# A change to a kernel

A Trainium2 kernel in raw Bass. Each change is traced through the code before it is run; then its result is given, and at the end why.

## The inputs

From the reference program:

~~~python
kernel_name = 'mk_audio_tower_d1_tok_audfeat512_r4_2a58a2'
~~~

The reference program's inputs, by name, type and shape:

~~~text
x: float32 [128, 750, 32]
L0_tok_W: float32 [512, 128]
L0_tok_b: float32 [128]
L0_attn_Wq: float32 [8, 128, 64]
L0_attn_Wk: float32 [8, 128, 64]
L0_attn_Wv: float32 [8, 128, 128]
L0_attn_Wlt: float32 [1024, 128]
L0_ffn_Wr: float32 [128, 8]
L0_ffn_br: float32 [8]
L0_ffn_W1: float32 [8, 128, 512]
L0_ffn_b1: float32 [8, 512]
L0_ffn_W2: float32 [8, 512, 128]
L0_ffn_b2: float32 [8, 128]
~~~

## The kernel

This version passes the check below. Parts that the changes do not touch are left out, as marked.

~~~python
from contextlib import ExitStack
import concourse.bass as bass
from concourse import mybir
ALU = mybir.AluOpType
ACT = mybir.ActivationFunctionType
F32 = mybir.dt.float32
F32R = mybir.dt.float32r
I32 = mybir.dt.int32
AX_X = mybir.AxisListType.X
P = 128
B, L, FEAT = 128, 750, 32
PATCH, STRIDE = 16, 8
S = (L - PATCH) // STRIDE + 1
D = 128
H, E = 8, 64
NE, FF = 8, 512
FC = FF // P
EPS = 1e-5
T = B * S
ROW = STRIDE * FEAT
NROW = S + 1
KC = ROW // P
GB = 4
NG = B // GB
GT = GB * S
HH = H // 2
UN = 2 * GB
LAG_T, LAG_M, LAG_V = 2, 3, 7
CT = 512
NCH = T // CT
RT = CT // P
NT = T // P
AC = H * D // P
# ... lines 34 to 39 left out
RING = 8
LAG_H, LAG_R, LAG_Y = 1, 2, 3
# ... lines 42 to 44 left out
def at_least(eng, sem, value):
    if isinstance(value, int) and value <= 0:
        return
    eng.wait_ge(sem, value)
def back(g, k, lag):
    k -= lag
    while k < 0:
        g, k = g - 1, k + UN
    return g, k
def exists(g):
    return not isinstance(g, int) or 0 <= g < NG
def build(nc, x, tok_w, tok_b, wq, wk, wv, wlt, wr, br, w1, b1, w2, b2, out):
# ... lines 57 to 63 left out
    with ExitStack() as ctx, nc.allow_non_contiguous_dma("biases once"):
        def sb(name, shape, dt=F32, stack=ctx):
            return stack.enter_context(nc.sbuf_tensor(name, shape, dt))
        def sem(name):
            return ctx.enter_context(nc.semaphore(name))
        ident = sb("ident", [P, P])
        center = sb("center", [P, P])
        average = sb("average", [P, P])
        ones = sb("ones", [P, P])
        before = sb("before", [P, P])
        wlt_h = sb("wlt_h", [P, AC, D], F32R)
# ... lines 75 to 80 stand in the diff
        before_r = sb("before_r", [P, P], F32R)
        ones_r = sb("ones_r", [P, P], F32R)
        power = sb("power", [P, GB])
# ... lines 84 to 95 stand in the diff
        xT = sb("xT", [P, KC, GB, NROW], stack=first)
        hT = sb("hT", [D, GT], stack=first)
        sqA = sb("sqA", [D, GT], stack=first)
        hcA = sb("hcA", [D, GT], stack=first)
        varA = sb("varA", [S, GB], stack=first)
        rstdA = sb("rstdA", [S, GB], stack=first)
        diag = sb("diag", [S, GB, S], stack=first)
# ... lines 103 to 109 stand in the diff
        expo = sb("expo", [S, 2, HH, S], stack=first)
# ... lines 111 to 120 stand in the diff
        padi = sb("padi", [1, NE], I32)
        whosei = sb("whosei", [1, TILES + 12], I32)
# ... lines 123 to 130 stand in the diff
        sqB = sb("sqB", [D, CT], stack=second)
        hcB = sb("hcB", [D, CT], stack=second)
        varB = sb("varB", [P, RT], stack=second)
        rstdB = sb("rstdB", [P, 2, RT], stack=second)
        lg = sb("lg", [P, RT, NE], stack=second)
        eq = sb("eq", [P, RT, NE], stack=second)
        key = sb("key", [P, RT, NE], stack=second)
        one1 = sb("one1", [P, RT, NE], stack=second)
        one2 = sb("one2", [P, RT, NE], stack=second)
        mask = sb("mask", [P, RT, NE], F32R, stack=second)
        place = sb("place", [P, RT, NE], stack=second)
        top = sb("top", [P, 8, RT], stack=second)
# ... lines 143 to 171 left out
        bank = [ctx.enter_context(nc.psum_tensor(f"bank{i}", [P, 512], F32)) for i in range(8)]
        front_ps, score_ps, probT_ps, mix_ps, val_ps = bank[0:2], bank[2:4], bank[4:6], bank[6], bank[7]
        turn_ps, proj_ps, tok_ps, res_ps, count_ps, hc_ps, var_ps = bank[0:2], bank[2], bank[3], bank[4], bank[5], bank[6], bank[7]
        xt_ps, hid_ps, back_ps, y_ps = bank[0], bank[1:3], bank[3:5], bank[5:7]
        ws_small, ws_tok, ws_qk, ws_v, ws_lt, ws_1, ws_2 = (sem(n) for n in (
            "ws_small", "ws_tok", "ws_qk", "ws_v", "ws_lt", "ws_1", "ws_2"))
        cs = sem("cs")
        qkT_done, qkT_kept, pair_done, pair_kept = (sem(n) for n in ("qkT_done", "qkT_kept", "pair_done", "pair_kept"))
        split_lt, split_12, split_b2, b2_moved = (sem(n) for n in ("split_lt", "split_12", "split_b2", "b2_moved"))
        x_in = [sem("x_in0"), sem("x_in1")]
# ... lines 182 to 194 stand in the diff
            "aT_done", "aTh_kept", "aTl_kept", "proj_done", "h1_kept"))
        hc2_done, sq2_kept, hcs2_kept, var2_done, var2_kept, rstd2_kept = (sem(n) for n in (
            "hc2_done", "sq2_kept", "hcs2_kept", "var2_done", "var2_kept", "rstd2_kept"))
        lg_done, route, mask_kept, gap_kept, gapexp_kept, count_done, posi_kept = (sem(n) for n in (
            "lg_done", "route", "mask_kept", "gap_kept", "gapexp_kept", "count_done", "posi_kept"))
        tok_done, trow1_kept, trow2_kept, res_done, res_kept, goal_kept = (sem(n) for n in (
            "tok_done", "trow1_kept", "trow2_kept", "res_done", "res_kept", "goal_kept"))
        scattered = [sem("scattered0"), sem("scattered1")]
        passed = sem("passed")
        table, pads_in, b1_in = sem("table"), sem("pads_in"), sem("b1_in")
        tile_in = [sem(f"tile_in{i}") for i in range(RING)]
        xt_done, xh_kept, xl_kept, goal_read = (sem(n) for n in ("xt_done", "xh_kept", "xl_kept", "goal_read"))
        hid_done, pre_kept, back_done, hidh_kept, hidl_kept, y_done, y_kept = (sem(n) for n in (
            "hid_done", "pre_kept", "back_done", "hidh_kept", "hidl_kept", "y_done", "y_kept"))
        y_out = [sem(f"y_out{i}") for i in range(4)]
# ... lines 210 to 215 stand in the diff
            mm(dst, wh, vh, start=start, stop=False)
            mm(dst, wh, vl, start=False, stop=False)
            return mm(dst, wl, vh, start=False, stop=stop)
# ... lines 219 to 252 left out
        def tile_experts(eng, i):
            sl = slice(RING * i, RING * i + 12) if isinstance(i, int) else bass.ds(RING * i, 12)
# ... lines 255 to 264 left out
        def first_part_over(eng):
            eng.wait_ge(h_out, 16 * NG)
            for half in (0, 1):
                eng.wait_ge(val_out[half], 16 * NG)
        @block.sync
        def _(sp):
# ... lines 271 to 277 stand in the diff
                    src = x_rows[g * GB:(g + 1) * GB, 0:NROW * ROW]
                else:
                    src = x_rows[bass.ds(g * GB, GB), 0:NROW * ROW]
                sp.dma_start(xin[:, q], src.rearrange("b (r c) -> r b c", c=ROW)).then_inc(x_in[q], 16)
            def store_h(g):
                at_least(sp, h_kept, g + 1)
                dst = h_dram[:, g * GT:(g + 1) * GT] if isinstance(g, int) else h_dram[:, bass.ds(g * GT, GT)]
                sp.dma_start(dst, hT[:]).then_inc(h_out, 16)
# ... lines 286 to 288 left out
            def step(g, k, i, q):
# ... lines 290 to 294 left out
                gv, h = back(g, k, LAG_V)
                if h % HH == HH - 1 and exists(gv):
                    half = h // HH
                    at_least(sp, val_kept, H * gv + h + 1)
                    dst = ax_in[gv * GB:(gv + 1) * GB] if isinstance(gv, int) else ax_in[bass.ds(gv * GB, GB)]
# ... lines 300 to 306 stand in the diff
                if isinstance(c, int):
# ... lines 308 to 316 stand in the diff
                    load_a(c + 2, i + 1, q)
            steps_second(sp, chunk)
            sp.wait_ge(table, 1)
            sp.dma_start(b1b[:], b1.rearrange("e f -> (e f)").partition_broadcast(P)).then_inc(b1_in, 16)
            sp.wait_ge(pads_in, 16 * (NE + SPARE))
            for half in (0, 1):
                sp.wait_ge(scattered[half], 16 * 2 * RT * ((NCH + 1 - half) // 2))
# ... lines 324 to 331 left out
            def rows(ap, c, first):
                sl = slice(first + c * CT, first + (c + 1) * CT) if isinstance(c, int) else bass.ds(c * CT + first, CT)
# ... lines 334 to 341 left out
        def _(pool):
# ... lines 343 to 357 left out
                                     base=0, pattern=[[-1, P]], channel_multiplier=1))
            const(pool.affine_select(out=before[:], in_=before[:], compare_op=ALU.is_gt, fill=0.0, base=0,
                                     pattern=[[1, P]], channel_multiplier=-1))
# ... lines 361 to 369 stand in the diff
                pool.tensor_tensor(low, src, high.bitcast(F32), ALU.subtract).then_inc(split_12, 1)
            def scale_prob(g, k):
                n = UN * g + k
# ... lines 373 to 375 left out
                nc.gpsimd.tensor_tensor(prob[:, k % 2], expo[:, k % 2],
                                        inv[:, k % 2].unsqueeze(2).to_broadcast([S, HH, S]), ALU.mult).then_inc(prob_kept, 1)
            def root(g):
                at_least(pool, var_kept, g + 1)
                at_least(pool, diag_kept, g)
                nc.gpsimd.tensor_tensor(rstdA[:], varA[:], power[0:S, :], ALU.pow).then_inc(rstd_kept, 1)
            def low_xn(g, q):
                at_least(pool, xnh_kept, g + 1)
                at_least(pool, z_done, H * g)
# ... lines 385 to 391 stand in the diff
                if exists(g):
# ... lines 393 to 418 stand in the diff
                ins.then_inc(goal_kept, 1)
                pool.wait_ge(goal_kept, laid[0])
            lay(pool.iota(base[:], pattern=[[ROOM, NE]], base=0, channel_multiplier=0,
# ... lines 422 to 447 left out
            def scatter(c, q, choice):
                if choice == 0:
                    pool_waits((goal_kept, LAID + 2 * c + 2), (trow1_kept, c + 1), (posi_kept, c + 1))
                else:
                    pool_waits((trow2_kept, c + 1))
                for r in range(RT):
                    pool.indirect_dma_start(
                        out=sorted_dram, out_offset=bass.IndirectOffsetOnAxis(ap=posi[:, q, choice, r:r + 1], axis=0),
# ... lines 456 to 467 stand in the diff
            pool.wait_ge(table, 1)
            for half in (0, 1):
                pool.wait_ge(scattered[half], 16 * 2 * RT * ((NCH + 1 - half) // 2))
# ... lines 471 to 474 left out
            def tile(n, i, q):
# ... lines 476 to 480 left out
                if is_tile(m):
                    qm = (q - LAG_Y - 1) % RING
# ... lines 483 to 488 left out
        def _(act):
            A = nc.scalar.activation
            act.dma_start(tokb[:], tok_b.rearrange("(d o) -> d o", o=1)).then_inc(ws_small, 16)
            act.dma_start(wrs[:], wr).then_inc(ws_small, 16)
            act.dma_start(brs[:], br.partition_broadcast(P)).then_inc(ws_small, 16)
            act.dma_start(b2raw[:], b2.rearrange("(o e) d -> o (e d)", o=1)).then_inc(ws_small, 16)
# ... lines 495 to 502 stand in the diff
                A(xT[:, c], front_ps[c][:, 0:GB * NROW].rearrange("p (b r) -> p b r", b=GB), ACT.Copy).then_inc(xT_kept, 1)
            def keep_h(g):
                at_least(act, h_done, g + 1)
                at_least(act, hc_done, g)
                at_least(act, h_out, 16 * g)
                A(hT[:], front_ps[0][:, 0:GT], ACT.Identity, bias=tokb[:]).then_inc(h_kept, 1)
            def keep_sq(g):
                at_least(act, hc_done, g + 1)
                at_least(act, var_done, g)
                A(sqA[:], front_ps[1][:, 0:GT], ACT.Square).then_inc(sq_kept, 1)
            def keep_hc(g):
                at_least(act, xnT_kept, g)
                A(hcA[:], front_ps[1][:, 0:GT], ACT.Copy).then_inc(hcs_kept, 1)
            def keep_xnh(g, q):
                at_least(act, xnT_kept, g + 1)
# ... lines 518 to 529 stand in the diff
                    for c in range(KC):
                        keep_xT(g + 1, c)
                if k == 1 and more:
                    keep_h(g + 1)
                gv, h = back(g, k, LAG_V)
                if exists(gv):
                    a = H * gv + h
                    half = h // HH
# ... lines 538 to 540 left out
                    A(val[:, half, :, h % HH, :], val_ps[:, 0:GT].rearrange("f (b i) -> f b i", b=GB),
                      ACT.Copy).then_inc(val_kept, 1)
                if exists(g):
                    n = UN * g + k
                    at_least(act, cent_kept, n + 1)
                    at_least(act, prob_kept, n - 1)
                    A(expo[:, k % 2], cent[:, k % 2], ACT.Exp, scale=1.0 / E).then_inc(exp_kept, 1)
# ... lines 548 to 570 stand in the diff
                m = AC * c + j
                at_least(act, aT_done, m + 1)
                at_least(act, proj_done, m - 1)
                A(aT_h[:, j % 2], turn_ps[j % 2][:], ACT.Copy).then_inc(aTh_kept, 1)
            def keep_sq2(c):
                at_least(act, hc2_done, c + 1)
                at_least(act, var2_done, c)
                A(sqB[:], hc_ps[:], ACT.Square).then_inc(sq2_kept, 1)
# ... lines 579 to 616 left out
            def send(c, i, q):
                at_least(act, sum2_kept, c + 1)
                sl = slice(c * CT, (c + 1) * CT) if isinstance(c, int) else bass.ds(c * CT, CT)
                act.dma_start(out[sl, :].rearrange("(r p) d -> p r d", p=P), osb[:, q]).then_inc(out_sent[q], 16)
            blocks(act, NCH, FIN, send)
            for q in range(FIN):
                act.wait_ge(out_sent[q], 16 * ((NCH - q + FIN - 1) // FIN))
# ... lines 624 to 642 stand in the diff
            for j in range(2):
                dve.wait_ge(pair_done, j + 1)
                src = bank[4 + j][:].rearrange("p (h d) -> p h d", h=4)
                V.tensor_copy(pair_h[:, 4 * j:4 * j + 4], src).then_inc(qkT_kept, 1)
                dve.wait_ge(qkT_kept, 5 + j)
                ins = V.tensor_tensor(pair_l[:, 4 * j:4 * j + 4], src, pair_h[:, 4 * j:4 * j + 4].bitcast(F32),
                                      ALU.subtract)
            ins.then_inc(pair_kept, 1)
# ... lines 651 to 654 left out
            def keep_diag(g):
                at_least(dve, rstd_kept, g + 1)
                at_least(dve, spread_done, g)
                V.tensor_tensor(diag[:], ident[0:S, 0:S].unsqueeze(1).to_broadcast([S, GB, S]),
                                rstdA[:].unsqueeze(2).to_broadcast([S, GB, S]), ALU.mult).then_inc(diag_kept, 1)
            def keep_xnT(g, q):
                at_least(dve, spread_done, g + 1)
# ... lines 662 to 683 stand in the diff
                    sc = score_ps[k % 2][0:S, 0:GT].rearrange("i (h j) -> i h j", h=HH)
                    at_least(dve, score_done, n + 1)
                    V.tensor_reduce(peak[:, k % 2], sc, AX_X, ALU.max).then_inc(peak_kept, 1)
                    at_least(dve, peak_kept, n + 1)
                    at_least(dve, exp_kept, n - 1)
                    V.tensor_tensor(cent[:, k % 2], sc, peak[:, k % 2].unsqueeze(2).to_broadcast([S, HH, S]),
                                    ALU.subtract).then_inc(cent_kept, 1)
                if exists(g + 1):
# ... lines 692 to 706 stand in the diff
                    if k == 3:
                        keep_xnT(g + 1, 1 - q)
            steps_first(dve, step)
            first_part_over(dve)
            def keep_aTl(c, j):
                at_least(dve, aTh_kept, AC * c + j + 1)
                at_least(dve, proj_done, AC * c + j - 1)
                V.tensor_tensor(aT_l[:, j % 2], turn_ps[j % 2][:], aT_h[:, j % 2].bitcast(F32),
                                ALU.subtract).then_inc(aTl_kept, 1)
            def keep_h1(c, i, q):
                at_least(dve, proj_done, AC * (c + 1))
                if isinstance(c, int):
                    dve.wait_ge(a_in[q], 32 * (c // 2 + 1))
# ... lines 720 to 726 stand in the diff
                V.tensor_scalar(varB[:], var_ps[:, 0:RT], EPS, None, ALU.add).then_inc(var2_kept, 1)
            def keep_trow(c, q):
                at_least(dve, tok_done, c + 1)
# ... lines 730 to 732 left out
                V.tensor_tensor(trow[:, q, 0, :, 0:D], tok_ps[:].rearrange("p (r d) -> p r d", r=RT),
                                rstdB[:, q].unsqueeze(2).to_broadcast([P, RT, D]), ALU.mult).then_inc(trow1_kept, 1)
            NR = 23
            step_no = [0]
            wide = lambda a: a.unsqueeze(2).to_broadcast([P, RT, NE])
            def link(c, ins):
# ... lines 739 to 760 stand in the diff
                at_least(dve, gapexp_kept, c + 1)
                link(c, V.tensor_scalar(top[:, 6], top[:, 3], 1.0, None, ALU.add))
                link(c, V.reciprocal(top[:, 7], top[:, 6]))
                link(c, V.tensor_tensor(top[:, 6], top[:, 7], top[:, 3], ALU.mult))
                dst = wtab[:, :, c * RT:(c + 1) * RT] if isinstance(c, int) else wtab[:, :, bass.ds(c * RT, RT)]
                link(c, V.tensor_copy(dst, top[:, 6:8]))
            def rows_of(c, q):
                at_least(dve, count_done, c + 1)
                dve.wait_ge(goal_kept, SETUP)
                link(c, V.tensor_tensor(place[:], count_ps[:, 64:64 + RT * NE].rearrange("p (r e) -> p r e", r=RT),
                                        base[:].unsqueeze(1).to_broadcast([P, RT, NE]), ALU.add))
                link(c, V.tensor_tensor(base[:], count_ps[:, 128:128 + NE], base[:], ALU.add))
                link(c, V.tensor_tensor(one2[:], one2[:], place[:], ALU.mult))
                link(c, V.tensor_reduce(posf[:, 0], one2[:], AX_X, ALU.add))
                link(c, V.tensor_tensor(one1[:], one1[:], place[:], ALU.mult))
                V.tensor_reduce(posf[:, 1], one1[:], AX_X, ALU.add).then_inc(route, 1)
                assert step_no[0] + 1 == NR, step_no
                at_least(dve, scattered[q], 16 * 2 * RT * (c // 2) if isinstance(c, int) else 8 * 2 * RT * (c - q))
                at_least(dve, route, NR * c + NR)
# ... lines 780 to 800 stand in the diff
                ins.then_inc(route, 1)
                dve.wait_ge(route, NR * NCH + done[0])
            then(V.tensor_copy(padi[:], base[0:1, :]))
            then(V.tensor_tensor(held[:], base[0:1, :], ebase[0:1, :], ALU.subtract))
# ... lines 805 to 855 left out
            def total_of(c, i, q):
                at_least(dve, y_in[q], 32 * (i + 1))
                at_least(dve, out_sent[q], 16 * i)
                for choice, kept in ((0, sum1_kept), (1, sum2_kept)):
                    if choice == 1:
                        at_least(dve, sum1_kept, c + 1)
                    for r in range(RT):
# ... lines 863 to 867 left out
                        ins = V.scalar_tensor_tensor(osb[:, q, r], yin[:, q, choice, r], w, res if choice == 0 else osb[:, q, r],
# ... lines 869 to 873 left out
        def _(pe):
            pe.wait_ge(cs, 9)
            pe.wait_ge(ws_qk, 32)
            for j in range(4):
                for m in range(4):
                    o = (4 * j + m) * E
                    ins = nc.tensor.transpose(bank[j][0:E, m * D:(m + 1) * D], raw[:, o:o + E], ident[:])
                ins.then_inc(qkT_done, 1)
            pe.wait_ge(qkT_kept, 4)
            for j in range(2):
                for m in range(4):
                    h = 4 * j + m
                    qT = raw[0:E, 2048 + h * D:2048 + (h + 1) * D]
                    kT = raw[0:E, 2048 + (H + h) * D:2048 + (H + h + 1) * D]
                    ins = mm(bank[4 + j][:, m * D:(m + 1) * D], qT, kT, start=True, stop=True)
# ... lines 889 to 895 stand in the diff
                    at_least(pe, x_in[q], 16 * (i + 1))
                for b in range(GB):
                    ins = nc.tensor.transpose(front_ps[c][:, b * NROW:(b + 1) * NROW],
                                              xin[:, q, b, c * P:(c + 1) * P], ident[0:NROW, 0:NROW])
                ins.then_inc(xT_done, 1)
            def embed(g):
                at_least(pe, xT_kept, KC * (g + 1))
                n = 0
                for late in (0, 1):
                    for c in range(KC):
                        ins = mm(front_ps[0][:, 0:GT], tokw[:, late * KC + c], xT[:, c, :, late:late + S],
# ... lines 907 to 912 left out
            def variance(g):
                at_least(pe, sq_kept, g + 1)
                for b in range(GB):
                    ins = mm(front_ps[0][0:S, b:b + 1], sqA[:, b * S:(b + 1) * S], average[:, 0:1], start=True, stop=True)
# ... lines 917 to 920 left out
            def turn_xn(g, q):
                at_least(pe, xnT_kept, g + 1)
                for b in range(GB):
                    ins = nc.tensor.transpose(front_ps[1][0:S, b * D:(b + 1) * D], xnT[:, q, b * S:(b + 1) * S], ident[:])
                ins.then_inc(xn_done, 1)
            def make_z(g, h):
                if h == 0:
# ... lines 928 to 934 stand in the diff
                      True, True).then_inc(z_done, 1)
            for c in range(KC):
                turn_x(0, c, 0, 0)
# ... lines 938 to 944 left out
            def step(g, k, i, q):
                more = exists(g + 1)
                if exists(g):
                    n = UN * g + k
                    half, b = k // GB, k % GB
# ... lines 950 to 953 left out
                if more:
# ... lines 955 to 960 left out
                    if k == 4:
                        turn_xn(g + 1, 1 - q)
                    for h in {5: (1,), 6: (3,), 7: (6,)}.get(k, ()):
# ... lines 964 to 972 stand in the diff
                    if k == 1:
                        centre(g + 1)
                    if k == 3:
                        spread(g + 1)
                    for h in {4: (0,), 5: (2,), 6: (4, 5), 7: (7,)}.get(k, ()):
                        make_z(g + 1, h)
                gt, kt = back(g, k, LAG_T)
# ... lines 980 to 986 stand in the diff
                gm, km = back(g, k, LAG_M)
# ... lines 988 to 1001 stand in the diff
                m = AC * c + j
                if j == 0:
                    if isinstance(c, int):
                        pe.wait_ge(a_in[q], 32 * (c // 2 + 1))
                    else:
# ... lines 1007 to 1013 stand in the diff
                if j == 0:
                    at_least(pe, h1_kept, c)
                at_least(pe, aTh_kept, m + 1)
                at_least(pe, aTl_kept, m + 1)
                three(proj_ps[:], wlt_h[:, j], wlt_l[:, j], aT_h[:, j % 2], aT_l[:, j % 2],
                      j == 0, j == AC - 1).then_inc(proj_done, 1)
# ... lines 1020 to 1023 left out
            def variance2(c):
                at_least(pe, sq2_kept, c + 1)
                at_least(pe, var2_kept, c)
                for r in range(RT):
                    ins = mm(var_ps[:, r:r + 1], sqB[:, r * P:(r + 1) * P], average[:, 0:1], start=True, stop=True)
                ins.then_inc(var2_done, 1)
            def logits(c):
                at_least(pe, hcs2_kept, c + 1)
                at_least(pe, posi_kept, c)
                for r in range(RT):
                    ins = mm(count_ps[:, r * NE:(r + 1) * NE], hcB[:, r * P:(r + 1) * P], wrs[:], start=True, stop=True)
# ... lines 1035 to 1045 left out
            def count(c):
# ... lines 1047 to 1052 left out
                for r in range(RT):
                    ins = mm(count_ps[:, 128:128 + NE], ones_r[:], mask[:, r], start=r == 0, stop=r == RT - 1)
# ... lines 1055 to 1060 left out
            def chunk(c, i, q, more):
                for j in range(AC + 1):
# ... lines 1063 to 1073 left out
                        project(c + 1, j - 1)
                    if j == 2:
                        turn_res(c, q)
                    if j == 4:
# ... lines 1078 to 1083 stand in the diff
            experts = {}
            def tile(n, i, q):
                if q == 0:
# ... lines 1087 to 1142 left out
~~~

## The check

Each version is built for the chip and then run in the instruction-level simulator with its race detector on. The run must end, and the outputs must be finite and agree with the reference within bounds. A version can fail by a data race, a semaphore race, a deadlock, NaN or inf, wrong values, a read of memory that it has not written, or a refusal by the build. The simulator fills memory that was never written with NaN and refuses most reads of bytes that still belong to an earlier tile. The race detector takes semaphore waits and drains, with what follows from them, as order. Queue order serves between TensorE's matmuls and transposes, except in the row-tile case below; on another engine it does not order a compute instruction's write after an earlier compute instruction's read, whatever the distance. It also counts as data races, when nothing orders them, two engines on one PSUM bank and 32-partition quadrant, reads included; two matmuls from different row tiles of one tiling mode into one bank and quadrant; and two Pool instructions in which different Q7 cores both read or both write the same 16 partitions, the cores being counted from each operand's start partition. A wait on an engine's compute instruction covers its earlier compute instructions. Most reads of SBUF or PSUM bytes last written under another tensor's name are refused, padding included.

## Change 1, to the kernel above

~~~diff
--- before.py
+++ after.py
@@ -75,6 +75,9 @@
         wlt_l = sb("wlt_l", [P, AC, D], F32R)
         w1_h = sb("w1_h", [D, NE * FF], F32R)
         w1_l = sb("w1_l", [D, NE * FF], F32R)
+        loading = ExitStack()
+        w2raw = sb("w2raw", [P, NE * FC, 2, D], stack=loading)
+        loading.close()
         w2s = sb("w2s", [P, NE * FC, 2, D], F32R)
         wrs = sb("wrs", [D, NE])
         brs = sb("brs", [P, NE])
@@ -84,12 +87,16 @@
         ones2 = sb("ones2", [2, P], F32R)
         b2s = sb("b2s", [2, NE * D], F32R)
         rank = sb("rank", [P, RT, NE])
+        arow0 = sb("arow0", [P, RT, H * D])
+        raw = arow0[:].rearrange("p r n -> p (r n)")
+        hch0 = sb("hch0", [D, CT])
         first = ExitStack()
         tokw = sb("tokw", [P, 2 * KC, D], stack=first)
         tokb = sb("tokb", [D, 1], stack=first)
         pair_h = sb("pair_h", [D, H, D], F32R, stack=first)
         pair_l = sb("pair_l", [D, H, D], F32R, stack=first)
-        wvs = sb("wvs", [D, H, D], stack=first)
+        wv_h = sb("wv_h", [D, H, D], F32R, stack=first)
+        wv_l = sb("wv_l", [D, H, D], F32R, stack=first)
         b2raw = sb("b2raw", [1, NE * D], stack=first)
         b2_l = sb("b2_l", [1, NE * D], F32R, stack=first)
         xin = sb("xin", [NROW, 2, GB, ROW], stack=first)
@@ -103,7 +110,8 @@
         xnT = sb("xnT", [D, 2, GT], stack=first)
         xn_h = sb("xn_h", [D, GT], F32R, stack=first)
         xn_l = sb("xn_l", [D, GT], F32R, stack=first)
-        xn = sb("xn", [S, 2, GB, D], stack=first)
+        xtok_h = sb("xtok_h", [S, 2, GB, D], F32R, stack=first)
+        xtok_l = sb("xtok_l", [S, 2, GB, D], F32R, stack=first)
         z = sb("z", [D, 2, GB, H, S], stack=first)
         peak = sb("peak", [S, 2, HH], stack=first)
         cent = sb("cent", [S, 2, HH, S], stack=first)
@@ -111,10 +119,13 @@
         total = sb("total", [S, 2, HH], stack=first)
         inv = sb("inv", [S, 2, HH], stack=first)
         prob = sb("prob", [S, 2, HH, S], stack=first)
-        probT = sb("probT", [S, 2, HH, S], stack=first)
-        mix = sb("mix", [D, H, GB, S], stack=first)
+        probT_h = sb("probT_h", [S, 2, HH, S], F32R, stack=first)
+        probT_l = sb("probT_l", [S, 2, HH, S], F32R, stack=first)
+        mix_room = w2s[:].rearrange("p a h d -> p (a h d)")
+        mix_h, mix_l = (mix_room[:, j * H * GT:(j + 1) * H * GT].rearrange("d (h b i) -> d h b i", h=H, b=GB)
+                        for j in (0, 1))
         val = sb("val", [D, 2, GB, HH, S], stack=first)
-        raw = sb("raw", [P, 4096], stack=first)
+        wv_raw = val[:].rearrange("d a b h i -> d (a b h i)")[:, 0:H * D].rearrange("d (h f) -> d h f", h=H)
         first.close()
         h1tok = sb("h1tok", [P, NT, D])
         wtab = sb("wtab", [P, 2, NT])
@@ -123,8 +134,8 @@
         wherei = sb("wherei", [1, TILES], I32)
         goals = sb("goals", [P, RING], I32)
         second = ExitStack()
-        arow = sb("arow", [P, 2, RT, H * D], stack=second)
-        hch = sb("hch", [D, 2, CT], stack=second)
+        arow = [arow0, sb("arow1", [P, RT, H * D], stack=second)]
+        hch = [hch0, sb("hch1", [D, CT], stack=second)]
         aT_h = sb("aT_h", [P, 2, CT], F32R, stack=second)
         aT_l = sb("aT_l", [P, 2, CT], F32R, stack=second)
         h1 = sb("h1", [D, 2, CT], stack=second)
@@ -182,13 +193,15 @@
         xT_done, xT_kept, h_done, h_kept, h_out = (sem(n) for n in ("xT_done", "xT_kept", "h_done", "h_kept", "h_out"))
         hc_done, sq_kept, hcs_kept, var_done, var_kept, rstd_kept, diag_kept, spread_done = (sem(n) for n in (
             "hc_done", "sq_kept", "hcs_kept", "var_done", "var_kept", "rstd_kept", "diag_kept", "spread_done"))
-        xnT_kept, xnh_kept, xnl_kept, xn_done, xn_kept = (sem(n) for n in (
-            "xnT_kept", "xnh_kept", "xnl_kept", "xn_done", "xn_kept"))
+        xnT_kept, xnh_kept, xnl_kept, xn_done, xtokh_kept, xtokl_kept = (sem(n) for n in (
+            "xnT_kept", "xnh_kept", "xnl_kept", "xn_done", "xtokh_kept", "xtokl_kept"))
         z_done, z_kept = sem("z_done"), sem("z_kept")
         score_done, peak_kept, cent_kept, exp_kept, total_kept, inv_kept = (sem(n) for n in (
             "score_done", "peak_kept", "cent_kept", "exp_kept", "total_kept", "inv_kept"))
-        prob_kept, probT_done, probT_kept = sem("prob_kept"), sem("probT_done"), sem("probT_kept")
-        mix_done, mix_kept, val_done, val_kept = (sem(n) for n in ("mix_done", "mix_kept", "val_done", "val_kept"))
+        prob_kept, probT_done, probTh_kept, probTl_kept = (sem(n) for n in (
+            "prob_kept", "probT_done", "probTh_kept", "probTl_kept"))
+        mix_done, mixh_kept, mixl_kept, val_done, val_kept = (sem(n) for n in (
+            "mix_done", "mixh_kept", "mixl_kept", "val_done", "val_kept"))
         val_out = [sem("val_out0"), sem("val_out1")]
         a_in = [sem("a_in0"), sem("a_in1")]
         aT_done, aTh_kept, aTl_kept, proj_done, h1_kept = (sem(n) for n in (
@@ -210,6 +223,7 @@
         y_in = [sem(f"y_in{i}") for i in range(FIN)]
         sum1_kept, sum2_kept = sem("sum1_kept"), sem("sum2_kept")
         out_sent = [sem(f"out_sent{i}") for i in range(FIN)]
+        Z_AT = {4: (0,), 5: (1, 2), 6: (3, 4, 5), 7: (6, 7)}
         block = ctx.enter_context(nc.Block())
         mm = nc.tensor.matmul
         def three(dst, wh, wl, vh, vl, start, stop):
@@ -271,7 +285,7 @@
             sp.dma_start(tokw[:], tok_w.rearrange("(c p) d -> p c d", p=P)).then_inc(ws_tok, 16)
             sp.dma_start(raw[:, 0:H * E], wq.rearrange("h d e -> d h e")).then_inc(ws_qk, 16)
             sp.dma_start(raw[:, H * E:2 * H * E], wk.rearrange("h d e -> d h e")).then_inc(ws_qk, 16)
-            sp.dma_start(wvs[:], wv.rearrange("h d f -> d h f")).then_inc(ws_v, 16)
+            sp.dma_start(wv_raw, wv.rearrange("h d f -> d h f")).then_inc(ws_v, 16)
             def load_x(g, i, q):
                 at_least(sp, xT_done, KC * (g - 1))
                 if isinstance(g, int):
@@ -300,7 +314,6 @@
                     sp.dma_start(dst[:, :, half * HH:(half + 1) * HH, :].rearrange("b f h i -> f b (h i)"),
                                  val[:, half].rearrange("f b h i -> f b (h i)")).then_inc(val_out[half], 16)
             steps_first(sp, step)
-            first_part_over(sp)
             def load_a(c, i, q):
                 at_least(sp, aT_done, AC * (c - 1))
                 at_least(sp, h1_kept, c - 1)
@@ -308,9 +321,13 @@
                     rows, cols = ax_rows[c * CT:(c + 1) * CT, :], h_dram[:, c * CT:(c + 1) * CT]
                 else:
                     rows, cols = ax_rows[bass.ds(c * CT, CT), :], h_dram[:, bass.ds(c * CT, CT)]
-                sp.dma_start(arow[:, q], rows.rearrange("(r p) n -> p r n", p=P)).then_inc(a_in[q], 16)
-                sp.dma_start(hch[:, q], cols).then_inc(a_in[q], 16)
+                sp.dma_start(arow[q][:], rows.rearrange("(r p) n -> p r n", p=P)).then_inc(a_in[q], 16)
+                sp.dma_start(hch[q][:], cols).then_inc(a_in[q], 16)
+            sp.wait_ge(split_12, 8)
+            for half in (0, 1):
+                sp.wait_ge(val_out[half], 16 * (CT // GT + 1))
             load_a(0, 0, 0)
+            first_part_over(sp)
             load_a(1, 0, 1)
             def chunk(c, i, q, more):
                 if not isinstance(c, int) or c + 2 < NCH:
@@ -361,9 +378,6 @@
             assert count[0] == 9
             for e in range(NE):
                 const(pool.memset(rank[:, :, e:e + 1], float(NE - e)))
-            pool.wait_ge(pair_kept, 1)
-            pool.wait_ge(split_lt, 2)
-            pool.dma_start(raw[:], w1.rearrange("e d f -> d e f")).then_inc(ws_1, 16)
             def split(src, high, low, n):
                 pool.tensor_copy(high, src).then_inc(split_12, 1)
                 pool.wait_ge(split_12, n)
@@ -385,7 +399,9 @@
                 nc.gpsimd.tensor_tensor(xn_l[:], xnT[:, q], xn_h[:].bitcast(F32), ALU.subtract).then_inc(xnl_kept, 1)
             root(0)
             low_xn(0, 0)
-            state = {"w": 0}
+            pool.wait_ge(pair_kept, 1)
+            pool.wait_ge(split_lt, 2)
+            pool.dma_start(raw, w1.rearrange("e d f -> d e f")).then_inc(ws_1, 16)
             def step(g, k, i, q):
                 if k == 2 and exists(g + 1):
                     root(g + 1)
@@ -393,26 +409,15 @@
                     scale_prob(g, k)
                 if k == 3 and exists(g + 1):
                     low_xn(g + 1, 1 - q)
-                if isinstance(g, int) and g in (0, 1) and k in (1, 3, 5, 7):
+                if isinstance(g, int) and g == 0 and k in (1, 3, 5, 7):
                     j = (k - 1) // 2
                     sl = slice(j * 1024, (j + 1) * 1024)
-                    src = raw[:, sl]
-                    if g == 0:
-                        if k == 1:
-                            pool.wait_ge(ws_1, 16)
-                        hi, lo = w1_h[:, sl], w1_l[:, sl]
-                    else:
-                        if k == 1:
-                            pool.wait_ge(ws_2, 16)
-                        hi, lo = w2s[:, 8 * j:8 * j + 8, 0], w2s[:, 8 * j:8 * j + 8, 1]
-                        src = src.rearrange("p (a d) -> p a d", d=D)
-                    state["w"] += 2
-                    split(src, hi, lo, state["w"] - 1)
-                    if g == 0 and k == 7:
-                        pool.wait_ge(split_12, state["w"])
-                        pool.dma_start(raw[:], w2.rearrange("e (c p) d -> p (e c) d", p=P)).then_inc(ws_2, 16)
+                    if k == 1:
+                        pool.wait_ge(ws_1, 16)
+                    split(raw[:, sl], w1_h[:, sl], w1_l[:, sl], 2 * j + 1)
             steps_first(pool, step)
             first_part_over(pool)
+            pool.dma_start(w2raw[:, :, 1], w2.rearrange("e (c p) d -> p (e c) d", p=P)).then_inc(ws_2, 16)
             laid = [0]
             def lay(ins):
                 laid[0] += 1
@@ -456,12 +461,17 @@
                         in_=trow[:, q, choice, r], in_offset=None).then_inc(scattered[q], 16)
             def chunk(c, i, q, more):
                 after_first = not isinstance(c, int) or c > 0
-                if after_first:
-                    scatter(c - 1, 1 - q, 0)
                 root2(c, q)
                 if after_first:
-                    scatter(c - 1, 1 - q, 1)
+                    for choice in (0, 1):
+                        scatter(c - 1, 1 - q, choice)
                 set_goals(c, q)
+                if isinstance(c, int) and c in (1, 2):
+                    if c == 1:
+                        pool.wait_ge(ws_2, 16)
+                    for j in (2 * c - 2, 2 * c - 1):
+                        a = slice(8 * j, 8 * j + 8)
+                        split(w2raw[:, a, 1], w2s[:, a, 0], w2s[:, a, 1], 8 + 2 * j + 1)
             steps_second(pool, chunk)
             for choice in (0, 1):
                 scatter(NCH - 1, (NCH - 1) % 2, choice)
@@ -495,8 +505,6 @@
             act.dma_start(raw[:, 2 * H * E:2 * H * E + AC * D], wlt.rearrange("(c p) d -> p c d", p=P)).then_inc(ws_lt, 16)
             act.wait_ge(ws_small, 4 * 16)
             act.wait_ge(cs, 9)
-            act.wait_ge(split_b2, 2)
-            act.dma_start(b2s[1:2, :].bitcast(F32), b2_l[:].bitcast(F32)).then_inc(b2_moved, 16)
             def keep_xT(g, c):
                 at_least(act, xT_done, KC * g + c + 1)
                 at_least(act, h_done, g)
@@ -518,12 +526,26 @@
                 at_least(act, z_done, H * g)
                 at_least(act, xnl_kept, g)
                 A(xn_h[:], xnT[:, q], ACT.Copy).then_inc(xnh_kept, 1)
+            def keep_xtokh(g, q):
+                at_least(act, xn_done, g + 1)
+                at_least(act, mix_done, UN * (g - 1))
+                A(xtok_h[:, q], front_ps[1][0:S, :].rearrange("t (b d) -> t b d", b=GB), ACT.Copy).then_inc(xtokh_kept, 1)
+            def keep_z(g, h, q):
+                at_least(act, z_done, H * g + h + 1)
+                at_least(act, score_done, UN * (g - 1))
+                A(z[:, q, :, h, :], front_ps[h % 2][:, 0:GT].rearrange("d (b j) -> d b j", b=GB),
+                  ACT.Copy).then_inc(z_kept, 1)
             for c in range(KC):
                 keep_xT(0, c)
             keep_h(0)
             keep_sq(0)
             keep_hc(0)
             keep_xnh(0, 0)
+            keep_xtokh(0, 0)
+            for h in range(H):
+                keep_z(0, h, 0)
+            act.wait_ge(split_b2, 2)
+            act.dma_start(b2s[1:2, :].bitcast(F32), b2_l[:].bitcast(F32)).then_inc(b2_moved, 16)
             def step(g, k, i, q):
                 more = exists(g + 1)
                 if k == 0 and more:
@@ -548,23 +570,28 @@
                 if k == 1 and more:
                     keep_sq(g + 1)
                     keep_hc(g + 1)
-                if k == 3 and more:
-                    keep_xnh(g + 1, 1 - q)
+                if k == 4 and more:
+                    keep_xtokh(g + 1, 1 - q)
+                if more:
+                    for h in Z_AT.get(k, ()):
+                        keep_z(g + 1, h, 1 - q)
                 gt, kt = back(g, k, LAG_T)
                 if exists(gt):
                     n = UN * gt + kt
                     at_least(act, probT_done, n + 1)
                     at_least(act, mix_done, n - 1)
-                    A(probT[:, kt % 2], probT_ps[kt % 2][0:S, 0:GT].rearrange("j (h i) -> j h i", h=HH),
-                      ACT.Copy).then_inc(probT_kept, 1)
+                    A(probT_h[:, kt % 2], probT_ps[kt % 2][0:S, 0:GT].rearrange("j (h i) -> j h i", h=HH),
+                      ACT.Copy).then_inc(probTh_kept, 1)
                 gm, km = back(g, k, LAG_M)
                 if exists(gm):
                     n = UN * gm + km
                     half, b = km // GB, km % GB
                     at_least(act, mix_done, n + 1)
                     at_least(act, val_done, H * gm + HH * half - HH)
-                    A(mix[:, half * HH:(half + 1) * HH, b, :],
-                      mix_ps[:, 0:GT].rearrange("d (h i) -> d h i", h=HH), ACT.Copy).then_inc(mix_kept, 1)
+                    A(mix_h[:, half * HH:(half + 1) * HH, b, :],
+                      mix_ps[:, 0:GT].rearrange("d (h i) -> d h i", h=HH), ACT.Copy).then_inc(mixh_kept, 1)
+                if k == 3 and more:
+                    keep_xnh(g + 1, 1 - q)
             steps_first(act, step)
             first_part_over(act)
             def keep_aTh(c, j):
@@ -624,19 +651,7 @@
         @block.vector
         def _(dve):
             V = nc.vector
-            dve.wait_ge(ws_small, 4 * 16)
-            V.tensor_copy(b2s[0:1, :], b2raw[:]).then_inc(split_b2, 1)
-            dve.wait_ge(split_b2, 1)
-            V.tensor_tensor(b2_l[:], b2raw[:], b2s[0:1, :].bitcast(F32), ALU.subtract).then_inc(split_b2, 1)
             dve.wait_ge(cs, 9)
-            V.tensor_copy(ones2[:], ones[0:2, :]).then_inc(split_b2, 1)
-            V.tensor_copy(ones_r[:], ones[:]).then_inc(split_b2, 1)
-            V.tensor_copy(before_r[:], before[:]).then_inc(split_b2, 1)
-            dve.wait_ge(ws_lt, 16)
-            lt = raw[:, 2 * H * E:2 * H * E + AC * D].rearrange("p (c d) -> p c d", c=AC)
-            V.tensor_copy(wlt_h[:], lt).then_inc(split_lt, 1)
-            dve.wait_ge(split_lt, 1)
-            V.tensor_tensor(wlt_l[:], lt, wlt_h[:].bitcast(F32), ALU.subtract).then_inc(split_lt, 1)
             for j in range(4):
                 dve.wait_ge(qkT_done, j + 1)
                 V.tensor_copy(raw[0:E, 2048 + 512 * j:2048 + 512 * (j + 1)], bank[j][0:E, :]).then_inc(qkT_kept, 1)
@@ -662,22 +677,31 @@
                 at_least(dve, hcs_kept, g + 1)
                 at_least(dve, score_done, UN * (g - 1))
                 V.tensor_tensor(xnT[:, q], front_ps[0][:, 0:GT], hcA[:], ALU.mult).then_inc(xnT_kept, 1)
-            def keep_xn(g, q):
-                at_least(dve, xn_done, g + 1)
+            def keep_xtokl(g, q):
+                at_least(dve, xtokh_kept, g + 1)
                 at_least(dve, mix_done, UN * (g - 1))
-                V.tensor_copy(xn[:, q], front_ps[1][0:S, :].rearrange("t (b d) -> t b d", b=GB)).then_inc(xn_kept, 1)
-            def keep_z(g, h, q):
-                at_least(dve, z_done, H * g + h + 1)
-                at_least(dve, score_done, UN * (g - 1))
-                V.tensor_copy(z[:, q, :, h, :],
-                              front_ps[h % 2][:, 0:GT].rearrange("d (b j) -> d b j", b=GB)).then_inc(z_kept, 1)
+                V.tensor_tensor(xtok_l[:, q], front_ps[1][0:S, :].rearrange("t (b d) -> t b d", b=GB),
+                                xtok_h[:, q].bitcast(F32), ALU.subtract).then_inc(xtokl_kept, 1)
             keep_var(0)
             keep_diag(0)
             keep_xnT(0, 0)
-            keep_xn(0, 0)
-            for h in range(H):
-                keep_z(0, h, 0)
-            Z_AT = {4: (0,), 5: (1, 2), 6: (3, 4, 5), 7: (6, 7)}
+            keep_xtokl(0, 0)
+            dve.wait_ge(ws_small, 4 * 16)
+            V.tensor_copy(b2s[0:1, :], b2raw[:]).then_inc(split_b2, 1)
+            dve.wait_ge(split_b2, 1)
+            V.tensor_tensor(b2_l[:], b2raw[:], b2s[0:1, :].bitcast(F32), ALU.subtract).then_inc(split_b2, 1)
+            V.tensor_copy(ones2[:], ones[0:2, :]).then_inc(split_b2, 1)
+            V.tensor_copy(ones_r[:], ones[:]).then_inc(split_b2, 1)
+            V.tensor_copy(before_r[:], before[:]).then_inc(split_b2, 1)
+            dve.wait_ge(ws_lt, 16)
+            lt = raw[:, 2 * H * E:2 * H * E + AC * D].rearrange("p (c d) -> p c d", c=AC)
+            V.tensor_copy(wlt_h[:], lt).then_inc(split_lt, 1)
+            dve.wait_ge(split_lt, 1)
+            V.tensor_tensor(wlt_l[:], lt, wlt_h[:].bitcast(F32), ALU.subtract).then_inc(split_lt, 1)
+            dve.wait_ge(ws_v, 16)
+            V.tensor_copy(wv_h[:], wv_raw).then_inc(split_lt, 1)
+            dve.wait_ge(split_lt, 3)
+            V.tensor_tensor(wv_l[:], wv_raw, wv_h[:].bitcast(F32), ALU.subtract).then_inc(split_lt, 1)
             def step(g, k, i, q):
                 if exists(g):
                     n = UN * g + k
@@ -692,15 +716,28 @@
                     if k == 2:
                         keep_var(g + 1)
                     if k == 4:
-                        keep_xn(g + 1, 1 - q)
-                    for h in Z_AT.get(k, ()):
-                        keep_z(g + 1, h, 1 - q)
+                        keep_xtokl(g + 1, 1 - q)
                 if exists(g):
                     at_least(dve, exp_kept, n + 1)
                     V.tensor_reduce(total[:, k % 2], expo[:, k % 2], AX_X, ALU.add).then_inc(total_kept, 1)
                     at_least(dve, total_kept, n + 1)
                     at_least(dve, prob_kept, n - 1)
                     V.reciprocal(inv[:, k % 2], total[:, k % 2]).then_inc(inv_kept, 1)
+                gt, kt = back(g, k, LAG_T)
+                if exists(gt):
+                    n = UN * gt + kt
+                    at_least(dve, probTh_kept, n + 1)
+                    V.tensor_tensor(probT_l[:, kt % 2], probT_ps[kt % 2][0:S, 0:GT].rearrange("j (h i) -> j h i", h=HH),
+                                    probT_h[:, kt % 2].bitcast(F32), ALU.subtract).then_inc(probTl_kept, 1)
+                gm, km = back(g, k, LAG_M)
+                if exists(gm):
+                    n = UN * gm + km
+                    half, b = km // GB, km % GB
+                    at_least(dve, mixh_kept, n + 1)
+                    V.tensor_tensor(mix_l[:, half * HH:(half + 1) * HH, b, :],
+                                    mix_ps[:, 0:GT].rearrange("d (h i) -> d h i", h=HH),
+                                    mix_h[:, half * HH:(half + 1) * HH, b, :].bitcast(F32),
+                                    ALU.subtract).then_inc(mixl_kept, 1)
                 if exists(g + 1):
                     if k == 2:
                         keep_diag(g + 1)
@@ -720,7 +757,7 @@
                 else:
                     dve.wait_ge(a_in[q], 16 * (c - q + 2))
                 at_least(dve, res_done, c - 1)
-                V.tensor_tensor(h1[:, q], proj_ps[:], hch[:, q], ALU.add).then_inc(h1_kept, 1)
+                V.tensor_tensor(h1[:, q], proj_ps[:], hch[q][:], ALU.add).then_inc(h1_kept, 1)
             def keep_var2(c):
                 at_least(dve, var2_done, c + 1)
                 at_least(dve, rstd2_kept, c)
@@ -739,22 +776,24 @@
                 step_no[0] += 1
                 ins.then_inc(route, 1)
                 dve.wait_ge(route, NR * c + step_no[0])
-            def choose(c, q):
+            def take_logits(c, q):
                 step_no[0] = 0
                 at_least(dve, lg_done, c + 1)
-                at_least(dve, count_done, c)
                 at_least(dve, rstd2_kept, c + 1)
                 link(c, V.tensor_tensor(lg[:], count_ps[:, 0:RT * NE].rearrange("p (r e) -> p r e", r=RT),
                                         wide(rstdB[:, q]), ALU.mult))
                 link(c, V.tensor_tensor(lg[:], lg[:], brs[:].unsqueeze(1).to_broadcast([P, RT, NE]), ALU.add))
-                for which, one, m, kk in ((0, one1, top[:, 0], top[:, 4]), (1, one2, top[:, 1], top[:, 5])):
-                    link(c, V.tensor_reduce(m, lg[:], AX_X, ALU.max))
-                    link(c, V.tensor_tensor(eq[:], lg[:], wide(m), ALU.is_equal))
-                    link(c, V.tensor_tensor(key[:], eq[:], rank[:], ALU.mult))
-                    link(c, V.tensor_reduce(kk, key[:], AX_X, ALU.max))
-                    link(c, V.tensor_tensor(one[:], rank[:], wide(kk), ALU.is_equal))
-                    if which == 0:
-                        link(c, V.scalar_tensor_tensor(lg[:], one[:], -3.0e38, lg[:], ALU.mult, ALU.add))
+            def largest(c, which, one):
+                m, kk = top[:, which], top[:, 4 + which]
+                link(c, V.tensor_reduce(m, lg[:], AX_X, ALU.max))
+                link(c, V.tensor_tensor(eq[:], lg[:], wide(m), ALU.is_equal))
+                link(c, V.tensor_tensor(key[:], eq[:], rank[:], ALU.mult))
+                link(c, V.tensor_reduce(kk, key[:], AX_X, ALU.max))
+                link(c, V.tensor_tensor(one[:], rank[:], wide(kk), ALU.is_equal))
+            def second_largest(c):
+                link(c, V.scalar_tensor_tensor(lg[:], one1[:], -3.0e38, lg[:], ALU.mult, ALU.add))
+                largest(c, 1, one2)
+                at_least(dve, count_done, c)
                 V.tensor_tensor(mask[:], one1[:], one2[:], ALU.add).then_inc(mask_kept, 1)
                 V.tensor_tensor(top[:, 2], top[:, 1], top[:, 0], ALU.subtract).then_inc(gap_kept, 1)
             def weigh(c):
@@ -780,21 +819,29 @@
                 V.tensor_copy(posi[:, q], posf[:]).then_inc(posi_kept, 1)
             for j in range(AC):
                 keep_aTl(0, j)
+            WEIGHED = 17
             def chunk(c, i, q, more):
                 keep_h1(c, i, q)
                 for j in range(AC):
                     if more:
                         keep_aTl(c + 1, j)
+                    if j == 1 and (not isinstance(c, int) or c > 0):
+                        step_no[0] = WEIGHED
+                        rows_of(c - 1, 1 - q)
                     if j == 3:
                         keep_var2(c)
                     if j == 4:
-                        choose(c, q)
+                        take_logits(c, q)
+                        largest(c, 0, one1)
                     if j == 5:
+                        second_largest(c)
                         keep_trow(c, q)
                     if j == 7:
                         weigh(c)
-                rows_of(c, q)
+                        assert step_no[0] == WEIGHED, step_no
             steps_second(dve, chunk)
+            step_no[0] = WEIGHED
+            rows_of(NCH - 1, (NCH - 1) % 2)
             done = [0]
             def then(ins):
                 done[0] += 1
@@ -889,7 +936,6 @@
                 ins.then_inc(pair_done, 1)
             pe.wait_ge(pair_kept, 1)
             pe.wait_ge(ws_tok, 16)
-            pe.wait_ge(ws_v, 16)
             def turn_x(g, c, i, q):
                 at_least(pe, z_kept, H * g)
                 if c == 0:
@@ -928,7 +974,7 @@
                     at_least(pe, xnh_kept, g + 1)
                     at_least(pe, xnl_kept, g + 1)
                 if h == 1:
-                    at_least(pe, xn_kept, g + 1)
+                    at_least(pe, xtokl_kept, g + 1)
                 if h >= 2:
                     at_least(pe, z_kept, H * g + h - 1)
                 three(front_ps[h % 2][:, 0:GT], pair_h[:, h], pair_l[:, h], xn_h[:], xn_l[:],
@@ -964,9 +1010,9 @@
                         make_z(g + 1, h)
                 gv, h = back(g, k, LAG_V)
                 if exists(gv):
-                    at_least(pe, mix_kept, UN * gv + (h // HH + 1) * GB)
+                    at_least(pe, mixl_kept, UN * gv + (h // HH + 1) * GB)
                     at_least(pe, val_kept, H * gv + h)
-                    mm(val_ps[:, 0:GT], wvs[:, h], mix[:, h], start=True, stop=True).then_inc(val_done, 1)
+                    three(val_ps[:, 0:GT], wv_h[:, h], wv_l[:, h], mix_h[:, h], mix_l[:, h], True, True).then_inc(val_done, 1)
                 if more:
                     if k == 0:
                         turn_x(g + 1, 1, i + q, 1 - q)
@@ -980,7 +1026,7 @@
                 if exists(gt):
                     n = UN * gt + kt
                     at_least(pe, prob_kept, n + 1)
-                    at_least(pe, probT_kept, n - 1)
+                    at_least(pe, probTl_kept, n - 1)
                     for m in range(HH):
                         ins = nc.tensor.transpose(probT_ps[kt % 2][0:S, m * S:(m + 1) * S], prob[:, kt % 2, m], ident[0:S, 0:S])
                     ins.then_inc(probT_done, 1)
@@ -988,14 +1034,15 @@
                 if exists(gm):
                     n = UN * gm + km
                     qm = q if k >= LAG_M else 1 - q
-                    at_least(pe, probT_kept, n + 1)
-                    at_least(pe, xn_kept, gm + 1)
-                    at_least(pe, mix_kept, n)
-                    mm(mix_ps[:, 0:GT], xn[:, qm, km % GB], probT[:, km % 2], start=True, stop=True).then_inc(mix_done, 1)
+                    at_least(pe, probTl_kept, n + 1)
+                    at_least(pe, xtokl_kept, gm + 1)
+                    at_least(pe, mixl_kept, n)
+                    three(mix_ps[:, 0:GT], xtok_h[:, qm, km % GB], xtok_l[:, qm, km % GB],
+                          probT_h[:, km % 2], probT_l[:, km % 2], True, True).then_inc(mix_done, 1)
+            pe.wait_ge(split_lt, 4)
             steps_first(pe, step)
             first_part_over(pe)
             pe.wait_ge(split_lt, 2)
-            pe.wait_ge(split_12, 16)
             pe.wait_ge(split_b2, 5)
             pe.wait_ge(b2_moved, 16)
             def turn_a(c, j, q):
@@ -1007,7 +1054,7 @@
                         pe.wait_ge(a_in[q], 16 * (c - q + 2))
                 at_least(pe, aTl_kept, m - 1)
                 for r in range(RT):
-                    ins = nc.tensor.transpose(turn_ps[j % 2][:, r * P:(r + 1) * P], arow[:, q, r, j * P:(j + 1) * P], ident[:])
+                    ins = nc.tensor.transpose(turn_ps[j % 2][:, r * P:(r + 1) * P], arow[q][:, r, j * P:(j + 1) * P], ident[:])
                 ins.then_inc(aT_done, 1)
             def project(c, j):
                 m = AC * c + j
@@ -1078,6 +1125,7 @@
                         turn_tok(c)
             steps_second(pe, chunk)
             pe.wait_ge(table, 1)
+            pe.wait_ge(split_12, 16)
             pe.wait_ge(posi_kept, NCH)
             pe.wait_ge(trow1_kept, NCH)
             pe.wait_ge(res_kept, NCH)
~~~

### Trace

1. Hunks in order:
   - `w2raw` is opened and closed just before `w2s`.
   - `raw` becomes a view of the permanent `arow0`, and `hch0` becomes permanent. `wv_h/wv_l`, `xtok_h/l` and `probT_h/l` replace single tensors. `mix_h/l` become views of `w2s`, and `wv_raw` a view of `val`.
   - `arow` and `hch` become lists. Semaphores and `Z_AT` are renamed or moved.
   - SP: `load_a(0)` moves before `first_part_over`.
   - Pool: the w1 load comes later, w2 is loaded after part one and split at chunks 1 and 2, and both scatters follow `root2`.
   - ACT takes `keep_xtokh` and `keep_z`; `keep_xnh` moves to the step's end.
   - DVE: setup moves later, low parts are added, `choose` is cut up, and `rows_of(c-1)` runs at `j == 1`.
   - PE: `three` for mix and val, new waits, and `split_12` 16 waited later.

2. Space. S = 92, GT = 368.
   - Permanent before `first`: 2560 + 8192 + 32768 + 32768 + 64 + 1024 + 16 + 512 + 4096 + 128 + 16384 + 2048 = 100560 bytes.
   - `first`: tokw, tokb, pairs, wv and b2 give 34820 with xin; xT, hT, sqA, hcA, the small ones and diag bring 43716; xnT, xn and xtok 57796; z 81348; the rest with probT and val 107940.
   - Total 208500. The Trainium skill's SBUF page gives about 208 KiB (212992) usable, so part one fits by over 4 KB before small paddings.
   - The second part gains 18432 permanent and loses 18432.

3. `w2raw` and `w2s` are both `[P, 32, 2, 128]` words, so they share addresses. Is a read refused by name?
   - The DMA writes `w2raw[:, :, 1]` and `split` reads that name. `high` is written and read as `w2s[:, a, 0]`. The subtract writes `w2s[:, a, 1]` over its own source, element for element.
   - Later reads use `w2s`, written under that name.
   - The mix views need 2*8*368 = 5888 of 8192 words, and are also named `w2s`.
   - The w2 DMA follows `first_part_over(pool)`. `val_out` comes after `val_kept`, after `val_done`, after the last mix reads.

4. `wv_raw` takes 1024 of val's 2944 words, name `val` throughout. ACT's first val write needs `val_done`, and PE issues that only after `pe.wait_ge(split_lt, 4)`, the last read of `wv_raw`. The removed `ws_v` wait is replaced by that chain. `wait_ge(split_lt, 3)` sees increments of one engine only.

5. `raw` on `arow0`: 4*1024 = 4096 words. The w1 load waits `pair_kept` 1 and `split_lt` 2, which covers PE's reads of q and k and DVE's of wlt. `load_a(0)` waits `split_12` 8, and w1 gives 4*2 = 8.

6. `load_a(0)` before `first_part_over`: are its sources in DRAM?
   - 512 rows need 5.6 batches of 92, inside two groups; the wait is 16*(512//368+1) = 32 per half.
   - SP has already issued all 32 groups. The guard on reusing `val` is in left-out lines.
   - No `h_out` wait stands here. SP has waited `h_kept` 32, and ACT's `keep_h(31)` waited `h_out` 16*31, so the first stores have landed.
   - `hch0` and `arow0` lie outside `first`, so no late reader of part one is struck. `load_a(1)` stays after the barrier.

7. `b2_l` is now read later by the ACT DMA. Its bytes (about 22 to 26 KB into `first`) become `h1tok`, whose data comes through PE work after `pe.wait_ge(b2_moved, 16)`.

8. Part one, new splits.
   - probT: PE bank reuse waits `probTl_kept` n-1. ACT rewrites `probT_h` after `mix_done` n-1, which implies DVE's read of n-2. `probT_l` follows `probTh_kept`.
   - mix: PE waits `mixl_kept` n. ACT waits `val_done` 8g+4*half-4, exactly the previous group's half.
   - xtok: both writers wait `mix_done` 8(g-1), the reader of g-2. `make_z` h=1 waits `xtokl_kept` before overwriting bank 1.
   - No two engines read one bank unordered, since DVE always waits for ACT's copy.

9. Part one, cycles.
   - Step 3: ACT copies mix, DVE makes `mix_l` then `keep_xnT`, and ACT then runs `keep_xnh`. With `keep_xnh` earlier this would close a loop; at the end it does not.
   - Step 6: PE z3 needs z1 kept (step 5), then val, then z4 needs z2 and z5 needs z3. ACT's z3 comes after the val copy and exp, which PE has fed, taking the score to be issued early in the step (left out).
   - Step 7: z7 needs z5, kept in step 6.
   - Startup: Pool does `root(0)` and `low_xn(0)` before its w1 wait, and ACT's z copies precede the `split_b2` wait. DVE reaches both through `keep_xtokl(0)`. No cycle.

10. Route counts: `take_logits` 2, `largest` 5, `second_largest` 1+5, `weigh` 4: 17 = WEIGHED. `rows_of` adds 5 and the final one: 23 = NR. At c=1, `rows_of(0)` waits 18 to 23 before `take_logits(1)` waits 24. After c=22, `step_no` is set to 17 again.

11. Reuse over the delay: `one1`, `one2` and `place` are consumed at j=1 with `route` waited, then rewritten at j=4. `mask` waits `count_done` c. `top` is not read by `rows_of`. `logits(c)` waits `posi_kept` c, given at DVE j=1 of chunk c; hcs2 must come first anyway.

12. Does PE's `count(c)` block a `turn_a` that DVE needs before the mask at j=5? Its place is in left-out lines. DVE emits the mask after `keep_aTl(c+1, 5)`. Nothing printed shows a cycle.

13. Pool: `root2(c)` needs `var2_kept` c+1 from j=3; scatter(c-1) needs `posi_kept` c from j=1. DVE's `rows_of(c-1)` needs older scatters only, so order holds. The last scatter after the steps is fed by the final `rows_of`.

14. The w2 split needs `c` to be a Python int at 1 and 2. If 2 came from a register, `split_12` would stop at 12 and PE's wait for 16 would hang. The peeling is in the left-out `steps_second`, so the printed lines show no failure.

15. Operands: in part one `three` gets F32R on all sides with K = 92 or 128 and 368 columns, one bank. The Pool splits touch SBUF only, same partitions in and out.

16. No fault follows from the printed lines. The riskiest access is the early `load_a(0)` over `raw`, closed by `sp.wait_ge(split_12, 8)` and the `val_out` waits. What remains open is a hang through peeling or `count`. The forecast is a pass.

Verdict before the run: it passes the check (chance of passing: 77 in 100).

### Result

The version passed the check.

## Why change 1 passed

A near version deadlocked:

~~~text
DeadlockException: Deadlock detected!
simulate(): machine quiescent with 28 timeline(s) still parked — deadlock:
  core 0 I-1647: parked on SemWait { wait: SyncWait { sync_type: semaphore, id: 131, ant_name: Some("xnT_kept"), wait_mode: sem_ge_imm, wait_value: Some(1), wait_reg: None }, receive_overhead_ns: 8 }
  core 0 I-3057: parked on SemWait { wait: SyncWait { sync_type: semaphore, id: 128, ant_name: Some("rstd_kept"), wait_mode: sem_ge_imm, wait_value: Some(1), wait_reg: None }, receive_overhead_ns: 7 }
[cut]
~~~

From that version to this one:

~~~diff
--- before.py
+++ after.py
@@ -379,7 +379,4 @@
             for e in range(NE):
                 const(pool.memset(rank[:, :, e:e + 1], float(NE - e)))
-            pool.wait_ge(pair_kept, 1)
-            pool.wait_ge(split_lt, 2)
-            pool.dma_start(raw, w1.rearrange("e d f -> d e f")).then_inc(ws_1, 16)
             def split(src, high, low, n):
                 pool.tensor_copy(high, src).then_inc(split_12, 1)
@@ -403,4 +400,7 @@
             root(0)
             low_xn(0, 0)
+            pool.wait_ge(pair_kept, 1)
+            pool.wait_ge(split_lt, 2)
+            pool.dma_start(raw, w1.rearrange("e d f -> d e f")).then_inc(ws_1, 16)
             def step(g, k, i, q):
                 if k == 2 and exists(g + 1):
@@ -571,6 +571,4 @@
                     keep_sq(g + 1)
                     keep_hc(g + 1)
-                if k == 3 and more:
-                    keep_xnh(g + 1, 1 - q)
                 if k == 4 and more:
                     keep_xtokh(g + 1, 1 - q)
@@ -593,4 +591,6 @@
                     A(mix_h[:, half * HH:(half + 1) * HH, b, :],
                       mix_ps[:, 0:GT].rearrange("d (h i) -> d h i", h=HH), ACT.Copy).then_inc(mixh_kept, 1)
+                if k == 3 and more:
+                    keep_xnh(g + 1, 1 - q)
             steps_first(act, step)
             first_part_over(act)
~~~

The easiest place to break was the start-up order. DVE now runs `keep_var(0)`, `keep_diag(0)`, `keep_xnT(0, 0)` and `keep_xtokl(0, 0)` before it splits wlt, so `split_lt` reaches 2 only after `keep_diag(0)` has passed its wait for `rstd_kept` 1. Only Pool's `root(0)` raises that. In this version `root(0)` and `low_xn(0, 0)` stand before `pool.wait_ge(split_lt, 2)`, so Pool serves DVE first.

In the near version those waits stood first: Pool waited for `split_lt` 2, DVE for `rstd_kept` 1, a cycle. The message shows a park on `rstd_kept` 1, likely in `keep_diag(0)`, and one on `xnT_kept` 1, which DVE would raise next. Pool's own park is in the cut part.

The near version held a second cycle, not run because the first stops it. At k = 3 ACT would wait in `keep_xnh(g + 1, 1 - q)` for `xnT_kept` before its probT and mix copies. DVE needs `probTh_kept` and `mixh_kept` before `keep_xnT`. Placing `keep_xnh` after both copies opens it.

The deciding rule comes from the code: each engine's block stops at a wait, and these waits would need each other.

On a chip. No chip run of this version is shown, and a pass in the simulator leaves that open.

The trace in hindsight. The forecast was right. Step 9 decided it: it names Pool doing `root(0)` and `low_xn(0)` before its w1 wait, and says an earlier `keep_xnh` "would close a loop". Those are both moves between the near version and this one.

Recounted and holding: 208500 bytes in part one against about 208 KiB, `split_12` 8 after w1 and 16 after w2, route 17 and 23, the `val_out` wait of 32, `h_out` 496 before the last store. One step is partly false. Step 11 says that `one1`, `one2` and `place` are all rewritten at j=4. Only `one1` is: `one2` is rewritten at j=5 in `second_largest`, and `place` only by `rows_of` at j=1 of the next chunk. Both come later than the step says, so its conclusion stands.

The result settles the doubts of steps 12 and 14 for the simulator: `count` closes no cycle, and chunks 1 and 2 both reach the w2 split. Steps 6, 9, 12, 13 and 14 rested partly on left-out lines. Step 16 ranked the early `load_a(0)` as riskiest, while the near run shows the start-up order was at least as fragile.

To carry over. When set-up work on one engine moves behind its first pipeline stage, list every other engine that waits for that set-up and check that it first issues what the pipeline stage needs. Do the same inside a step when a new low-part subtraction makes one engine wait for another's copy.
